# A change to a kernel

A Trainium2 kernel in Tile for eight cores. Each change is traced through the code before it is run; then its result is given, and at the end why.

## The inputs

From the reference program:

~~~python
kernel_name = 'mk_decoder_preln_d1_seqx_r8_b0f0e4'
~~~

The reference program's inputs, by name, type and shape, before any split over the cores:

~~~text
x: bfloat16 [64, 64, 128]
ctx_1024: bfloat16 [64, 64, 128]
L0_attn_Wv: bfloat16 [128, 128]
L0_attn_bv: bfloat16 [128]
L0_attn_Wo: bfloat16 [128, 128]
L0_attn_bo: bfloat16 [128]
L0_ffn_router_w: bfloat16 [7, 128]
L0_ffn_routing_bias: bfloat16 [7]
L0_ffn_sw1: bfloat16 [352, 128]
L0_ffn_sw2: bfloat16 [128, 352]
L0_ffn_sw3: bfloat16 [352, 128]
L0_ffn_ew1: bfloat16 [7, 352, 128]
L0_ffn_ew2: bfloat16 [7, 128, 352]
L0_ffn_ew3: bfloat16 [7, 352, 128]
~~~

## The kernel

This version passes the check below.

~~~python
import concourse.bass as bass
import concourse.tile as tile
from concourse import mybir
from concourse.libnrt import PhysicalAddress
from concourse.libnrt import get_dma_mask_from_physical, logical_to_physical_core_id
F32 = mybir.dt.float32
BF16 = mybir.dt.bfloat16
I32 = mybir.dt.int32
F16 = mybir.dt.float16
ACT = mybir.ActivationFunctionType
ALU = mybir.AluOpType
AX = mybir.AxisListType
ENG = mybir.EngineType
CORES = ("core_a", "core_b", "hbm")
def input_shard_spec():
    return {"x": (CORES, None, None), "ctx_1024": (CORES, None, None)}
def kernel(tc, ins, outs):
    nc = tc.nc
    with tc.sbuf_pool(name="sb", bufs=1) as sb, tc.sbuf_pool(name="fb", bufs=1) as fb, tc.psum_pool(name="ps", bufs=5) as psp, tc.psum_pool(name="pl", bufs=3) as plp, \
            nc.allow_non_contiguous_dma(reason="small weights"), nc.allow_low_precision(reason="bf16 data"):
        body(tc, nc, ins, outs, sb, fb, psp, plp)
def body(tc, nc, ins, outs, sb, fb, psp, plp):
    out = outs[0]
    I = 352
    NF = 8
    def ps(dt=F32):
        n = 512 if dt == F32 else 1024
        return psp.tile([128, n], dt, name="ps", tag="ps")
    def pl():
        return plp.tile([128, 512], F32, name="pl", tag="pl")
    xn = sb.tile([128, 4, 128], BF16, name="xn")
    x_v = ins["x"].rearrange("(c m x) q d -> c (x q) m d", c=2, m=2)
    nc.sync.dma_start(out=xn[:, 0:2, :], in_=x_v[0])
    nc.scalar.dma_start(out=xn[:, 2:4, :], in_=x_v[1])
    nc.scalar.preload_act_table_set("natural_log_exp_and_others")
    wvT = sb.tile([128, 128], BF16, name="wvT")
    nc.sync.dma_start_transpose(out=wvT[:], in_=ins["L0_attn_Wv"][:, :])
    woT = sb.tile([128, 128], BF16, name="woT")
    nc.sync.dma_start_transpose(out=woT[:], in_=ins["L0_attn_Wo"][:, :])
    ctxT = sb.tile([128, 512], BF16, name="ctxT")
    nc.sync.dma_start_transpose(out=ctxT[:], in_=ins["ctx_1024"].rearrange("b q d -> (b q) d"))
    ident = sb.tile([128, 128], BF16, name="ident")
    nc.vector.memset(ident[:], 1.0)
    mk = sb.tile([128, 4, 4], F32, name="mk")
    nc.vector.memset(mk[:], 1.0)
    nc.gpsimd.affine_select(out=ident[:], in_=ident[:], pattern=[[-1, 128]], base=0, channel_multiplier=1,
                            compare_op=ALU.is_equal, fill=0.0)
    nc.gpsimd.affine_select(out=mk[:], in_=mk[:], pattern=[[-32, 4], [-8, 4]], base=0, channel_multiplier=1,
                            compare_op=ALU.is_ge, fill=0.0)
    nc.gpsimd.affine_select(out=mk[:], in_=mk[:], pattern=[[32, 4], [8, 4]], base=7, channel_multiplier=-1,
                            compare_op=ALU.is_ge, fill=0.0)
    ones = sb.tile([1, 128], BF16, name="ones")
    nc.vector.memset(ones[:], 1.0)
    eps = sb.tile([128, 1], F32, name="eps")
    nc.vector.memset(eps[:], 1e-5)
    vbd = [sb.tile([128, 4, 16, 2, 9], BF16, name="vbd%d" % a) for a in range(2)]
    for a in range(2):
        nc.vector.memset(vbd[a][:], 0.0)
        for b2 in range(2):
            nc.vector.memset(vbd[a][64 * b2:64 * b2 + 64, :, :, b2, 8:9], 1.0)
    mask = sb.tile([128, 4], F32, name="mask")
    nc.vector.tensor_reduce(out=mask[:], in_=mk[:].rearrange("p g j -> p j g"), axis=AX.X, op=ALU.add)
    bv = sb.tile([128, 1], BF16, name="bv")
    nc.gpsimd.dma_start(out=bv[:], in_=ins["L0_attn_bv"].rearrange("(p o) -> p o", o=1))
    bvr = sb.tile([1, 128], BF16, name="bvr")
    nc.gpsimd.dma_start(out=bvr[:], in_=ins["L0_attn_bv"].rearrange("(o p) -> o p", o=1))
    xr = sb.tile([128, 2, 2, 128], BF16, name="xr")
    for c in range(2):
        for gh in range(2):
            for gp in range(2):
                q0 = 32 * gh + 16 * gp
                nc.gpsimd.dma_start(out=xr[64 * gp:64 * gp + 64, c, gh, :], in_=ins["x"][4 * c:4 * c + 4, q0:q0 + 16, :])
    wo_s = nc.dram_tensor("wo_s", [8, 16, 128], BF16)
    nc.gpsimd.dma_start(out=wo_s.rearrange("d l e -> l d e"), in_=woT[:])
    bo = sb.tile([128, 128], BF16, name="bo")
    nc.gpsimd.dma_start(out=bo[:], in_=ins["L0_attn_bo"].rearrange("(o p) -> o p", o=1).broadcast_to([128, 128]))
    cs = sb.tile([128, 4, 128], BF16, name="cs")
    c_v = ins["ctx_1024"].rearrange("(c m x) q d -> c m q x d", c=2, m=2)
    for c in range(2):
        for m in range(2):
            nc.gpsimd.dma_start(out=cs[64 * m:64 * m + 64, 2 * c:2 * c + 2, :], in_=c_v[c, m])
    wor = sb.tile([128, 16, 128], BF16, name="wor")
    nc.gpsimd.dma_start(out=wor[:].rearrange("p l e -> p (l e)"),
                      in_=wo_s.rearrange("d l e -> d (l e)").unsqueeze(0).broadcast_to([16, 8, 2048]))
    rwT = sb.tile([128, 7], BF16, name="rwT")
    nc.gpsimd.dma_start(out=rwT[:], in_=ins["L0_ffn_router_w"].rearrange("e c -> c e"))
    rb = sb.tile([128, 7], BF16, name="rb")
    nc.gpsimd.dma_start(out=rb[:], in_=ins["L0_ffn_routing_bias"].rearrange("(o e) -> o e", o=1).broadcast_to([128, 7]))
    xres = sb.tile([128, 2, 2, 128], F32, name="xres")
    nc.gpsimd.tensor_tensor(out=xres[:], in0=xr[:], in1=bo[:].unsqueeze(1).unsqueeze(1).broadcast_to([128, 2, 2, 128]), op=ALU.add)
    for b2 in range(2):
        s = slice(64 * b2, 64 * b2 + 64)
        nc.gpsimd.tensor_copy(out=vbd[1][s, :, :, b2, 0:8], in_=cs[s].rearrange("p r (h d) -> p r h d", d=8))
    perm = sb.tile([128, 2, 2, 128], BF16, name="perm")
    nc.gpsimd.memset(perm[:], 0.0)
    iv = ident[:].rearrange("p (g m x r) -> p m x g r", g=2, m=2, x=2)
    for gh in range(2):
        for m in range(2):
            nc.gpsimd.tensor_copy(out=perm[:, gh, m].rearrange("p (x h g r) -> p h x g r", x=2, h=2, g=2)[:, gh], in_=iv[:, m])
    CAP = 160
    NS = 7 * CAP
    iota = sb.tile([128, NS], F16, name="iota")
    nc.gpsimd.iota(iota[:], pattern=[[1, NS]], base=0, channel_multiplier=0, allow_small_or_imprecise_dtypes=True)
    pidx = sb.tile([128, 9], F32, name="pidx")
    nc.gpsimd.iota(pidx[:, 0:7], pattern=[[CAP, 7]], base=0, channel_multiplier=1, allow_small_or_imprecise_dtypes=True)
    for e in range(8):
        nc.gpsimd.iota(pidx[32 * (e % 4):32 * (e % 4) + 32, 7 + e // 4:8 + e // 4], pattern=[[0, 1]],
                       base=CAP * e + 128 if e < 7 else -64, channel_multiplier=1, allow_small_or_imprecise_dtypes=True)
    erow = sb.tile([1, 4, 7], BF16, name="erow")
    nc.gpsimd.iota(erow[:], pattern=[[0, 4], [CAP, 7]], base=0, channel_multiplier=0, allow_small_or_imprecise_dtypes=True)
    wrow = sb.tile([128, 7], F32, name="wrow")
    nc.gpsimd.iota(wrow[:], pattern=[[1, 7]], base=0, channel_multiplier=0, allow_small_or_imprecise_dtypes=True)
    nc.gpsimd.tensor_scalar(out=wrow[:], in0=wrow[:], scalar1=-2.0 ** -18, scalar2=None, op0=ALU.mult)
    rev = sb.tile([128, 7], F32, name="rev")
    nc.gpsimd.iota(rev[:], pattern=[[-1, 7]], base=7, channel_multiplier=0, allow_small_or_imprecise_dtypes=True)
    ltri = sb.tile([128, 128], BF16, name="ltri")
    nc.gpsimd.memset(ltri[:], 1.0)
    nc.gpsimd.affine_select(out=ltri[:], in_=ltri[:], pattern=[[1, 128]], base=-1, channel_multiplier=-1, compare_op=ALU.is_ge, fill=0.0)
    onesb = sb.tile([128, 128], BF16, name="onesb")
    nc.gpsimd.memset(onesb[:], 1.0)
    onesh = sb.tile([128, 128], F16, name="onesh")
    nc.gpsimd.memset(onesh[:], 1.0)
    identh = sb.tile([128, 128], F16, name="identh")
    nc.gpsimd.tensor_copy(out=identh[:], in_=ident[:])
    w1T = sb.tile([128, NF * I], BF16, name="w1T")
    w3T = sb.tile([128, NF * I], BF16, name="w3T")
    w2T = sb.tile([128, 3, NF, 128], BF16, name="w2T")
    ew1 = ins["L0_ffn_ew1"].rearrange("e i c -> (e i) c")
    ew3 = ins["L0_ffn_ew3"].rearrange("e i c -> (e i) c")
    ew2 = ins["L0_ffn_ew2"].rearrange("e c i -> (e c) i")
    T = nc.sync.dma_start_transpose
    T(out=w1T[:, 7 * I:], in_=ins["L0_ffn_sw1"][:, :])
    T(out=w3T[:, 7 * I:], in_=ins["L0_ffn_sw3"][:, :])
    T(out=w2T[:, 0:2, 7, :], in_=ins["L0_ffn_sw2"][:, 0:256])
    T(out=w2T[:, 2, 7, :], in_=ins["L0_ffn_sw2"][:, 224:352])
    T(out=w1T[:, :7 * I], in_=ew1)
    T(out=w3T[:, :7 * I], in_=ew3)
    T(out=w2T[:, 0:2, 0:7, :].rearrange("p k e c -> p k (e c)"), in_=ew2[:, 0:256])
    T(out=w2T[:, 2, 0:7, :].rearrange("p e c -> p (e c)"), in_=ew2[:, 224:352])
    def layernorm(xin, nt, tag):
        st = sb.tile([128, nt, 6], F32, name="st" + tag)
        mv = sb.tile([128, nt, 2], F32, name="mv" + tag)
        for i in range(nt):
            nc.vector.bn_stats(out=st[:, i, :], in_=xin[:, i, :])
        for i in range(nt):
            nc.vector.bn_aggr(out=mv[:, i, :], in_=st[:, i, :])
        lg = sb.tile([128, nt], F32, name="lg" + tag)
        rs = sb.tile([128, nt], F32, name="rs" + tag)
        nc.scalar.activation(out=lg[:], in_=mv[:, :, 1], func=ACT.Ln, bias=eps[:])
        nc.scalar.activation(out=rs[:], in_=lg[:], func=ACT.Exp, scale=-0.5)
        xl = sb.tile([128, nt, 128], BF16, name="xl" + tag)
        for i in range(nt):
            nc.vector.tensor_scalar(out=xl[:, i, :], in0=xin[:, i, :], scalar1=mv[:, i, 0:1], scalar2=rs[:, i:i + 1],
                                    op0=ALU.subtract, op1=ALU.mult)
        return xl
    def transposes(xl, nt):
        tp = ps(BF16)
        for i in range(nt):
            nc.tensor.transpose(tp[:, 128 * i:128 * i + 128], xl[:, i, :], ident[:])
        return tp
    rds = sb.tile([128, 4, 16, 2], F32, name="rds")
    def safe_scores(kT, k0, qm, c, tag):
        es = [sb.tile([128, 2, 4, 64], BF16, name="E%s%d%d" % (tag, c, g)) for g in range(4)]
        mx = sb.tile([128, 4, 2], F32, name="mx%s%d" % (tag, c))
        df = sb.tile([128, 4, 2, 64], F32, name="df%s%d" % (tag, c))
        pe = sb.tile([128, 4, 128], BF16, name="pe%s%d" % (tag, c))
        for g in range(4):
            r = slice(32 * g, 32 * g + 32)
            S = ps()
            Sv = S[:].rearrange("p (j m k) -> p j m k", j=4, m=2)
            for j in range(4):
                for m in range(2):
                    for X in range(2):
                        nc.tensor.matmul(Sv[64 * X:64 * X + 64, j, m, :], lhsT=qm[r, j, 2 * m + X, :], rhs=kT[r, k0(m, X):k0(m, X) + 64],
                                         start=True, stop=True)
            nc.vector.tensor_reduce(out=mx[:], in_=Sv, axis=AX.X, op=ALU.max)
            nc.vector.tensor_tensor(out=df[:], in0=Sv, in1=mx[:].unsqueeze(3).broadcast_to([128, 4, 2, 64]), op=ALU.subtract)
            nc.scalar.activation(out=pe[:], in_=df[:].rearrange("p j m k -> p j (m k)"), func=ACT.Exp, scale=8 ** -0.5)
            tp = ps(BF16)
            for j in range(4):
                nc.tensor.transpose(tp[:, 128 * j:128 * j + 128], pe[:, j, :], ident[:])
            for X in range(2):
                nc.vector.tensor_copy(out=es[g][:, X], in_=tp[:, 0:512].rearrange("p (j x q) -> p x j q", j=4, x=2)[:, X])
        return es
    def scores(kT, k0, qm, c, tag):
        S = [ps() for g in range(4)]
        for X in range(2):
            for m in range(2):
                for g in range(4):
                    r = slice(32 * g, 32 * g + 32)
                    nc.tensor.matmul(S[g][64 * m:64 * m + 64, 256 * X:256 * X + 256].rearrange("p (j q) -> p j q", j=4),
                                     lhsT=kT[r, k0(m, X):k0(m, X) + 64],
                                     rhs=qm[r, :, 2 * m + X, :], start=True, stop=True)
        es = []
        for g in range(4):
            e = sb.tile([128, 2, 4, 64], BF16, name="E%s%d%d" % (tag, c, g))
            nc.scalar.activation(out=e[:].rearrange("p a b c -> p (a b c)"), in_=S[g][:], func=ACT.Exp, scale=8 ** -0.5)
            es.append(e)
        return es
    def pv(es, v, c, tag, dt):
        O = ps()
        Ov = O[:, 0:288].rearrange("p (h b d) -> p h b d", h=16, b=2)
        for g in range(4):
            for j in range(4):
                for X in range(2):
                    nc.tensor.matmul(Ov[64 * X:64 * X + 64, 4 * g + j].rearrange("p b d -> p (b d)"), lhsT=es[g][:, X, j, :],
                                     rhs=v[:, 2 * c + X, 4 * g + j].rearrange("p b d -> p (b d)"), start=True, stop=True)
        rd = rds[:, 2 * (tag == "b") + c]
        nc.vector.reciprocal(out=rd, in_=Ov[:, :, :, 8])
        on = sb.tile([128, 2, 128], dt, name="on%s%d" % (tag, c))
        nc.vector.tensor_tensor(out=on[:].rearrange("p b (h d) -> p h b d", d=8), in0=Ov[:, :, :, 0:8],
                                in1=rd.unsqueeze(3).broadcast_to([128, 16, 2, 8]), op=ALU.mult)
        return on
    bvf = sb.tile([128, 1], F32, name="bvf")
    qkv = []
    for c in range(2):
        xl1 = layernorm(xn[:, 2 * c:2 * c + 2, :], 2, "a%d" % c)
        tp = transposes(xl1, 2)
        xlT = sb.tile([128, 256], BF16, name="xlT%d" % c)
        nc.scalar.copy(out=xlT[:], in_=tp[:, 0:256])
        if c == 0:
            nc.vector.tensor_copy(out=bvf[:], in_=bv[:])
        pp = ps()
        nc.tensor.matmul(pp[:, 0:256], lhsT=wvT[:], rhs=xlT[:], start=True, stop=True)
        pT = sb.tile([128, 256], BF16, name="pT%d" % c)
        nc.scalar.activation(out=pT[:], in_=pp[:, 0:256], func=ACT.Identity, bias=bvf[:])
        pm = sb.tile([128, 4, 4, 64], BF16, name="pm%d" % c)
        for j in range(4):
            nc.vector.tensor_scalar(out=pm[:, j].rearrange("p x q -> p (x q)"), in0=pT[:], scalar1=mask[:, j:j + 1], scalar2=None, op0=ALU.mult)
        qkv.append((xlT, pT, pm))
    x1 = [None] * 2
    x2 = [None] * 2
    xl3s = [None] * 2
    xl3T = sb.tile([128, 512], BF16, name="xl3T")
    last_pool = []
    def after(ins, name):
        tc.add_manual_dep(ins, name, mybir.DependencyInfo(mybir.DependencyClass.NoSync, mybir.DependencyReason.DATA), reason="order")
    def layer(c, scores):
        xlT, pT, pm = qkv[c]
        es1 = scores(pT, lambda m, X: 128 * m + 64 * X, pm, c, "a")
        vp = ps()
        for X in range(2):
            o = vp[:, 128 * X:128 * X + 128]
            for m in range(2):
                k0 = 128 * m + 64 * X
                nc.tensor.matmul(o[64 * m:64 * m + 64], lhsT=xlT[:, k0:k0 + 64], rhs=wvT[:], start=True, stop=False)
                nc.tensor.matmul(o[64 * m:64 * m + 64], lhsT=ones[:, 0:64], rhs=bvr[:], start=False, stop=True)
        for m in range(2):
            s = slice(64 * m, 64 * m + 64)
            nc.vector.tensor_copy(out=vbd[0][s, 2 * c:2 * c + 2, :, m, 0:8], in_=vp[s, 0:256].rearrange("p (r h d) -> p r h d", r=2, d=8))
        yield
        on = pv(es1, vbd[0], c, "a", BF16)
        yield
        tps = [transposes(on, 2) for i in range(2)]
        oTs = [sb.tile([128, 10, 4, 4, 4], BF16, name="oTv%d" % c), sb.tile([128, 6, 4, 4, 4], BF16, name="oTs%d" % c)]
        tl = [tp[:, 0:256].rearrange("p (z l) -> p l z", l=16) for tp in tps]
        for y in range(4):
            nc.vector.tensor_tensor(out=oTs[0][:, :, y], in0=tl[0][:, 0:10, 4 * y:4 * y + 4].unsqueeze(2).broadcast_to([128, 10, 4, 4]),
                                    in1=mask[:].unsqueeze(1).unsqueeze(3).broadcast_to([128, 10, 4, 4]), op=ALU.mult)
        for j in range(4):
            nc.scalar.mul(out=oTs[1][:, :, :, j, :], in_=tl[1][:, 10:16].rearrange("p l (y q) -> p l y q", y=4), mul=mask[:, j:j + 1])
        yield
        A = [ps() for g in range(2)]
        for l in range(16):
            for g in range(4):
                r = slice(32 * g, 32 * g + 32)
                p0 = 64 * (g % 2)
                nc.tensor.matmul(A[g // 2][p0:p0 + 64, 0:128], lhsT=oTs[l // 10][r, l % 10].rearrange("p y j q -> p (y j q)"), rhs=wor[r, l, :],
                                 start=l == 0, stop=l == 15)
        x1[c] = sb.tile([128, 2, 128], F32, name="x1%d" % c)
        for gh in range(2):
            nc.vector.tensor_tensor(out=x1[c][:, gh, :], in0=A[gh][:, 0:128], in1=xres[:, c, gh, :], op=ALU.add)
        hl = [sb.tile([128, 2, 128], BF16, name="hl%d%d" % (c, i)) for i in range(2)]
        nc.gpsimd.tensor_copy(out=hl[0][:], in_=x1[c][:])
        last_pool[:] = [nc.gpsimd.tensor_tensor(out=hl[1][:], in0=x1[c][:], in1=hl[0][:], op=ALU.subtract)]
        yield
        xl2 = layernorm(x1[c], 2, "b%d" % c)
        yield
        tps = [transposes(xl2, 2) for i in range(2 - c)]
        qm = sb.tile([128, 4, 4, 64], BF16, name="qm%d" % c)
        for j in (0, 2, 1, 3):
            o = qm[:, j].rearrange("p x (h r) -> p h x r", h=4)
            i = tps[(j // 2) * (c == 0)][:, 0:256].rearrange("p (h x r) -> p h x r", h=4, x=4)
            if j > 1 and c == 0:
                nc.scalar.mul(out=o, in_=i, mul=mask[:, j:j + 1])
            else:
                nc.vector.tensor_scalar(out=o, in0=i, scalar1=mask[:, j:j + 1], scalar2=None, op0=ALU.mult)
        es2 = (scores(ctxT, lambda m, X: 64 * (4 * c + 2 * m + X), qm, c, "b"))
        yield
        xp = pl()
        for m in range(2):
            for i in range(4):
                nc.tensor.matmul(xp[:, 128 * m:128 * m + 128], lhsT=perm[:, i % 2, m, :], rhs=hl[i // 2][:, i % 2, :], start=i == 0, stop=i == 3)
        yield
        on = pv(es2, vbd[1], c, "b", F32)
        x2[c] = sb.tile([128, 2, 128], F32, name="x2%d" % c)
        nc.vector.tensor_tensor(out=x2[c][:], in0=xp[:, 0:256].rearrange("p (m d) -> p m d", m=2), in1=on[:], op=ALU.add)
        yield
        xl3 = layernorm(x2[c], 2, "c%d" % c)
        xl3s[c] = xl3
        tp = transposes(xl3, 2)
        nc.vector.tensor_copy(out=xl3T[:, 256 * c:256 * c + 256], in_=tp[:, 0:256])
    pmax = sb.tile([128, 4], F32, name="pmax")
    oh = sb.tile([128, 4, 7], BF16, name="oh")
    def router():
        lg = sb.tile([128, 4, 7], F32, name="lgt")
        pr_ = sb.tile([128, 4, 7], F32, name="probs")
        eq = sb.tile([128, 4, 7], F32, name="eq")
        fst = sb.tile([128, 4], F32, name="fst")
        lp = ps()
        for i in range(4):
            nc.tensor.matmul(lp[:, 7 * i:7 * i + 7], lhsT=xl3T[:, 128 * i:128 * i + 128], rhs=rwT[:], start=True, stop=True)
        nc.vector.tensor_tensor(out=lg[:], in0=lp[:, 0:28].rearrange("p (t e) -> p t e", t=4),
                                in1=rb[:].unsqueeze(1).broadcast_to([128, 4, 7]), op=ALU.add)
        nc.vector.tensor_scalar(out=lg[:], in0=lg[:], scalar1=50.0, scalar2=-50.0, op0=ALU.min, op1=ALU.max)
        nc.scalar.activation(out=pr_[:], in_=lg[:], func=ACT.Tanh, scale=0.5)
        nc.vector.tensor_scalar(out=pr_[:], in0=pr_[:], scalar1=0.5, scalar2=0.5, op0=ALU.mult, op1=ALU.add)
        nc.vector.tensor_reduce(out=pmax[:], in_=pr_[:], axis=AX.X, op=ALU.max)
        nc.vector.tensor_tensor(out=eq[:], in0=pr_[:], in1=pmax[:].unsqueeze(2).broadcast_to([128, 4, 7]), op=ALU.is_equal)
        nc.vector.tensor_tensor(out=eq[:], in0=eq[:], in1=rev[:].unsqueeze(1).broadcast_to([128, 4, 7]), op=ALU.mult)
        nc.vector.tensor_reduce(out=fst[:], in_=eq[:], axis=AX.X, op=ALU.max)
        nc.vector.tensor_tensor(out=oh[:], in0=eq[:], in1=fst[:].unsqueeze(2).broadcast_to([128, 4, 7]), op=ALU.is_equal)
    xg = sb.tile([128, NS], BF16, name="xg")
    slot = sb.tile([128, 4], F32, name="slot")
    zmax = sb.tile([128, 4], F32, name="zmax")
    dg = sb.tile([128, 4, 128], F16, name="dg")
    pms = []
    xgps = []
    cums = []
    ohs = []
    eqs = []
    last_x = []
    cmx = sb.tile([128, 1], F32, name="cmx")
    csm = sb.tile([128, 1], F32, name="csm")
    def dispatch(c):
        lp = ps()
        for i in range(2):
            o = lp[:, 7 * i:7 * i + 7]
            nc.tensor.matmul(o, lhsT=xl3T[:, 256 * c + 128 * i:256 * c + 128 * i + 128], rhs=rwT[:], start=True, stop=False)
            nc.tensor.matmul(o, lhsT=ones[:], rhs=rb[0:1, :], start=False, stop=True)
        z = sb.tile([128, 2, 7], F32, name="z%d" % c)
        nc.vector.tensor_scalar(out=z[:], in0=lp[:, 0:14].rearrange("p (t e) -> p t e", t=2), scalar1=16.6, scalar2=-50.0,
                                op0=ALU.min, op1=ALU.max)
        nc.vector.tensor_tensor(out=z[:], in0=z[:], in1=wrow[:].unsqueeze(1).broadcast_to([128, 2, 7]), op=ALU.add)
        zm = zmax[:, 2 * c:2 * c + 2]
        nc.vector.tensor_reduce(out=zm, in_=z[:], axis=AX.X, op=ALU.max)
        ohc = oh[:, 2 * c:2 * c + 2, :]
        ohs_ = nc.vector.tensor_tensor(out=ohc, in0=z[:], in1=zm.unsqueeze(2).broadcast_to([128, 2, 7]), op=ALU.is_equal)
        ohs.append(ohs_.ins.name)
        cum = ps()
        cv = cum[:, 0:14].rearrange("p (t e) -> p t e", t=2)
        nc.tensor.matmul(cv, lhsT=ones[:], rhs=erow[:, 0:2, :], start=True, stop=False)
        for t in range(2 * c):
            nc.tensor.matmul(cv, lhsT=onesb[:], rhs=oh[:, t:t + 1, :].broadcast_to([128, 2, 7]), start=False, stop=False)
        nc.tensor.matmul(cv[:, 1:2], lhsT=onesb[:], rhs=oh[:, 2 * c:2 * c + 1, :], start=False, stop=False)
        cums.append(nc.tensor.matmul(cv, lhsT=ltri[:], rhs=ohc, start=False, stop=True).ins.name)
        if c == 1:
            for t in range(4):
                nc.tensor.matmul(cum[:, 64:71], lhsT=onesb[:], rhs=oh[:, t, :], start=t == 0, stop=t == 3)
        sl = sb.tile([128, 2, 7], F32, name="sl%d" % c)
        nc.vector.tensor_tensor(out=sl[:], in0=cv, in1=ohc, op=ALU.mult)
        nc.vector.tensor_reduce(out=slot[:, 2 * c:2 * c + 2], in_=sl[:], axis=AX.X, op=ALU.add)
        yield
        for t in (2 * c, 2 * c + 1):
            p_ = sb.tile([128, NS], BF16, name="pm_%d" % t)
            eq_ = nc.vector.tensor_scalar(out=p_[:], in0=iota[:], scalar1=slot[:, t:t + 1], scalar2=None, op0=ALU.is_equal)
            if t:
                after(eq_.ins, ohs[1])
            pms.append(p_)
            eqs.append(eq_.ins.name)
        if c == 1:
            nc.vector.tensor_reduce(out=cmx[:], in_=cum[:, 64:71], axis=AX.X, op=ALU.max)
            nc.vector.tensor_reduce(out=csm[:], in_=cum[:, 64:71], axis=AX.X, op=ALU.add)
        yield
        if c == 0:
            xgps.extend([pl(), pl()])
        for t in (2 * c, 2 * c + 1):
            for i in range(2):
                mm = nc.tensor.matmul(xgps[i][:], lhsT=xl3s[c][:, t % 2, :], rhs=pms[t][:, 512 * i:512 * i + 512], start=t == 0, stop=t == 3)
                if t + i:
                    after(mm.ins, cums[1])
                last_x[:] = [mm.ins.name]
        yield
        for t in (2 * c, 2 * c + 1):
            nc.scalar.mul(out=dg[:, t, :], in_=identh[:], mul=slot[:, t:t + 1])
    chunks = [layer(0, scores), layer(1, scores)]
    routes = [dispatch(0), dispatch(1)]
    for c in (0, 1, 0, 1, 0, 1, 0, 1, 0, 0, 1, 1, 0, 1, 0, 1, 0):
        next(chunks[c], 0)
    next(routes[0])
    gsh = [sb.tile([128, 512], BF16, name="g%d" % k) for k in range(3)]
    hs = {}
    def shared_mm(k, c):
        k0 = 7 * I + (0, 128, 224)[k]
        h = ps()
        cc = slice(256 * c, 256 * c + 256)
        ms = [nc.tensor.matmul(h[:, 0:256], lhsT=w1T[:, k0:k0 + 128], rhs=xl3T[:, cc], start=True, stop=True),
              nc.tensor.matmul(h[:, 256:512], lhsT=w3T[:, k0:k0 + 128], rhs=xl3T[:, cc], start=True, stop=True)]
        hs[k, c] = h
        return ms
    def shared_silu(k, c):
        s = sb.tile([128, 256], BF16, name="s%d%d" % (k, c))
        nc.scalar.activation(out=s[:], in_=hs[k, c][:, 0:256], func=ACT.Silu)
        hs[k, c] = (hs[k, c], s)
    def shared_g(k, c):
        h, s = hs[k, c]
        g = nc.vector.tensor_tensor(out=gsh[k][:, 256 * c:256 * c + 256], in0=s[:], in1=h[:, 256:512], op=ALU.mult)
        if c == 0:
            after(g.ins, eqs[3])
    shared_mm(0, 0)
    shared_mm(1, 0)
    assert next(chunks[1], 0) == 0
    tc.keep_in_program_order(nc.scalar.preload_act_table_set("silu_and_others"))
    next(routes[1])
    next(routes[0])
    next(routes[0])
    shared_silu(0, 0)
    shared_silu(1, 0)
    shared_mm(2, 0)
    shared_silu(2, 0)
    pool_mark = last_pool[0].ins.name
    after(nc.gpsimd.memset(w2T[0:32, 2, :, :], 0.0).ins, pool_mark)
    zero = sb.tile([128, 512], BF16, name="zero")
    nc.gpsimd.memset(zero[:], 0.0)
    next(routes[1])
    next(routes[1])
    nc.scalar.copy(out=xg[:, 0:512], in_=xgps[0][:])
    xgp = ps()
    for t in range(4):
        last_x[:] = [nc.tensor.matmul(xgp[:, 0:NS - 1024], lhsT=xl3s[t // 2][:, t % 2, :], rhs=pms[t][:, 1024:NS], start=t == 0, stop=t == 3).ins.name]
    nc.vector.tensor_copy(out=xg[:, 1024:NS], in_=xgp[:, 0:NS - 1024])
    for g in routes:
        next(g, 0)
    for k in range(3):
        shared_g(k, 0)
    ysb = sb.tile([128, 9, 128], BF16, name="ysb")
    nc.gpsimd.memset(ysb[96:128, 8, :], 0.0)
    yov = pl()
    ges = []
    last_h = []
    def hidden(e):
        h1 = ps()
        h3 = ps()
        for k in range(3):
            k0 = e * I + (0, 128, 224)[k]
            nc.tensor.matmul(h1[:, CAP * k:CAP * k + CAP], lhsT=w1T[:, k0:k0 + 128], rhs=xg[:, CAP * e:CAP * e + CAP], start=True, stop=True)
        for k in range(3):
            k0 = e * I + (0, 128, 224)[k]
            last_h[:] = [nc.tensor.matmul(h3[:, CAP * k:CAP * k + CAP], lhsT=w3T[:, k0:k0 + 128], rhs=xg[:, CAP * e:CAP * e + CAP], start=True, stop=True).ins.name]
        s = sb.tile([128, 3 * CAP], BF16, name="se%d" % e)
        nc.scalar.activation(out=s[:], in_=h1[:, 0:3 * CAP], func=ACT.Silu)
        g = sb.tile([128, 3, CAP], BF16, name="ge%d" % e)
        nc.vector.tensor_tensor(out=g[:].rearrange("p k n -> p (k n)"), in0=s[:], in1=h3[:, 0:3 * CAP], op=ALU.mult)
        ges.append(g)
    def down(e):
        y = ps()
        for k in range(3):
            last_h[:] = [nc.tensor.matmul(y[:, 0:128], lhsT=ges[e][:, k, 0:128], rhs=w2T[:, k, e, :], start=k == 0, stop=k == 2).ins.name]
        nc.scalar.copy(out=ysb[:, e, :], in_=y[:, 0:128])
    def overflow(i, n):
        prev = last_h[0]
        for k in range(3):
            for e in range(4 * i, 4 * i + n):
                o = 32 * (e % 4)
                after(nc.tensor.matmul(yov[o:o + 32, 128 * i:128 * i + 128], lhsT=ges[e][:, k, 128:160], rhs=w2T[:, k, e, :],
                                       start=k == 0, stop=k == 2).ins, prev)
        nc.vector.tensor_copy(out=ysb[0:32 * n, 7 + i, :], in_=yov[0:32 * n, 128 * i:128 * i + 128])
    srow = sb.tile([128, 512], F16, name="srow")
    pmT = sb.tile([128, 9, 512], BF16, name="pmT")
    pc = sb.tile([128, 4], F32, name="pc")
    tw = sb.tile([128, 4], F32, name="tw")
    rtw = sb.tile([128, 4], F32, name="rtw")
    csh = sb.tile([128, 4], F32, name="csh")
    pw = sb.tile([128, 4], F32, name="pw")
    acc = sb.tile([128, 4, 128], F32, name="acc")
    def slot_rows():
        srp = ps()
        nc.tensor.matmul(srp[:], lhsT=onesh[:], rhs=dg[:].rearrange("p t q -> p (t q)"), start=True, stop=True)
        nc.vector.tensor_copy(out=srow[:], in_=srp[:])
    def back(h, eng):
        return eng.tensor_scalar(out=pmT[:, h, :], in0=srow[:], scalar1=pidx[:, h:h + 1], scalar2=None, op0=ALU.is_equal).ins.name
    pfast = sb.tile([128, 4], F32, name="pfast")
    def weights(pmax):
        nc.vector.tensor_scalar(out=pc[:], in0=pmax[:], scalar1=1e-8, scalar2=1.0 - 1e-8, op0=ALU.max, op1=ALU.min)
        nc.vector.tensor_scalar(out=tw[:], in0=pc[:], scalar1=0.5, scalar2=1e-8, op0=ALU.add, op1=ALU.add)
        nc.vector.tensor_scalar(out=tw[:], in0=tw[:], scalar1=0.5, scalar2=2.0, op0=ALU.max, op1=ALU.min)
        nc.vector.reciprocal(out=rtw[:], in_=tw[:])
        nc.vector.tensor_scalar(out=csh[:], in0=rtw[:], scalar1=0.5, scalar2=None, op0=ALU.mult)
        nc.vector.tensor_tensor(out=pw[:], in0=pc[:], in1=rtw[:], op=ALU.mult)
    def sums():
        nc.scalar.activation(out=pfast[:], in_=zmax[:], func=ACT.Tanh, scale=0.5)
        nc.vector.tensor_scalar(out=pfast[:], in0=pfast[:], scalar1=0.5, scalar2=0.5, op0=ALU.mult, op1=ALU.add)
        weights(pfast)
    def shared_down():
        ysh = pl()
        for t in range(4):
            for k in range(3):
                nc.tensor.matmul(ysh[:, 128 * t:128 * t + 128], lhsT=gsh[k][:, 128 * t:128 * t + 128], rhs=w2T[:, k, 7, :],
                                 start=k == 0, stop=k == 2)
        return ysh
    def shared_add(ysh):
        for t in range(4):
            nc.scalar.mul(out=acc[:, t, :], in_=ysh[:, 128 * t:128 * t + 128], mul=csh[:, t:t + 1])
        for c in range(2):
            nc.gpsimd.tensor_tensor(out=acc[:, 2 * c:2 * c + 2, :], in0=acc[:, 2 * c:2 * c + 2, :], in1=x2[c][:], op=ALU.add)
    ok = sb.tile([128, 128], F32, name="ok")
    ok2 = sb.tile([128, 128], F32, name="ok2")
    okm = sb.tile([128, 1], F32, name="okm")
    okb = sb.tile([128, 1], BF16, name="okb")
    bad = sb.tile([1, 1], I32, name="bad")
    def check():
        nc.vector.tensor_scalar(out=csm[:], in0=csm[:], scalar1=512.0, scalar2=None, op0=ALU.is_equal)
        after(nc.vector.tensor_reduce(out=okm[:], in_=ok[:], axis=AX.X, op=ALU.min).ins, eqs[3])
        nc.vector.scalar_tensor_tensor(out=okb[:], in0=cmx[:], scalar=float(CAP), in1=okm[:], op0=ALU.is_le, op1=ALU.mult)
        nc.vector.tensor_tensor(out=okb[:], in0=okb[:], in1=csm[:], op=ALU.mult)
    def check_sum():
        tot = ps()
        after(nc.tensor.matmul(tot[0:1, 0:1], lhsT=okb[:], rhs=onesb[:, 0:1], start=True, stop=True).ins, last_h[0])
        nc.vector.tensor_scalar(out=bad[:], in0=tot[0:1, 0:1], scalar1=-1.0, scalar2=128.0, op0=ALU.mult, op1=ALU.add)
    slot_rows()
    hidden(0)
    nc.scalar.copy(out=xg[:, 512:1024], in_=xgps[1][:])
    yr = pl()
    nc.tensor.matmul(yr[:], lhsT=onesb[:], rhs=zero[:], start=True, stop=False)
    def scatter(h, t, last=False):
        nc.tensor.matmul(yr[:, 128 * t:128 * t + 128], lhsT=pmT[:, h, 128 * t:128 * t + 128], rhs=ysb[:, h, :], start=False, stop=last)
    hidden(1)
    back(7, nc.gpsimd)
    back(8, nc.gpsimd)
    back(6, nc.gpsimd)
    for k in range(3):
        after(shared_mm(k, 1)[0].ins, last_x[0])
        shared_silu(k, 1)
        shared_g(k, 1)
    rv = rds[:].rearrange("p a h m -> p (a h m)")
    nc.gpsimd.tensor_scalar(out=ok[:], in0=rv, scalar1=1e-30, scalar2=None, op0=ALU.is_gt)
    nc.gpsimd.tensor_scalar(out=ok2[:], in0=rv, scalar1=1e30, scalar2=None, op0=ALU.is_lt)
    nc.gpsimd.tensor_tensor(out=ok[:], in0=ok[:], in1=ok2[:], op=ALU.mult)
    down(0)
    ysh = shared_down()
    back(0, nc.vector)
    hidden(2)
    down(1)
    sums()
    shared_add(ysh)
    back(1, nc.vector)
    hidden(3)
    down(2)
    back(2, nc.vector)
    hidden(4)
    down(3)
    overflow(0, 4)
    back(3, nc.vector)
    hidden(5)
    down(4)
    check()
    back(4, nc.vector)
    hidden(6)
    check_sum()
    down(5)
    back(5, nc.vector)
    down(6)
    overflow(1, 3)
    for h in (0, 1, 2, 3, 4, 5, 7):
        for t in range(4):
            scatter(h, t)
    for t in range(4):
        for h in (8, 6):
            scatter(h, t, h == 6 and t == 3)
    mine = [sb.tile([128, 2, 128], BF16, name="mine%d" % c) for c in range(2)]
    flag = nc.values_load(bad[:], min_val=0, max_val=128)
    with tc.If(flag > 0, preferred_fallthrough_block=False):
        sb = fb
        chunks = [layer(c, safe_scores) for c in range(2)]
        for g in chunks:
            for _ in g:
                pass
        wts = sb.tile([128, 8, 4], F32, name="wts")
        router()
        weights(pmax)
        nc.vector.tensor_copy(out=wts[:, 7, :], in_=csh[:])
        nc.vector.tensor_tensor(out=wts[:, 0:7, :].rearrange("p e t -> p t e"), in0=oh[:], in1=pw[:].unsqueeze(2).broadcast_to([128, 4, 7]), op=ALU.mult)
        s = sb.tile([128, 512], BF16, name="s")
        g3 = sb.tile([128, 3, 512], BF16, name="g3")
        for c in range(2):
            nc.vector.tensor_copy(out=acc[:, 2 * c:2 * c + 2, :], in_=x2[c][:])
        for f in range(8):
            for k in range(3):
                k0 = f * I + (0, 128, 224)[k]
                h1 = ps()
                h3 = ps()
                nc.tensor.matmul(h1[:], lhsT=w1T[:, k0:k0 + 128], rhs=xl3T[:], start=True, stop=True)
                nc.tensor.matmul(h3[:], lhsT=w3T[:, k0:k0 + 128], rhs=xl3T[:], start=True, stop=True)
                nc.scalar.activation(out=s[:], in_=h1[:], func=ACT.Silu)
                nc.vector.tensor_tensor(out=g3[:, k, :], in0=s[:], in1=h3[:], op=ALU.mult)
            y = ps()
            for t in range(4):
                for k in range(3):
                    nc.tensor.matmul(y[:, 128 * t:128 * t + 128], lhsT=g3[:, k, 128 * t:128 * t + 128], rhs=w2T[:, k, f, :],
                                     start=k == 0, stop=k == 2)
            for t in range(4):
                nc.vector.scalar_tensor_tensor(out=acc[:, t, :], in0=y[:, 128 * t:128 * t + 128], scalar=wts[:, f, t:t + 1],
                                               in1=acc[:, t, :], op0=ALU.mult, op1=ALU.add)
        nc.vector.memset(pw[:], 0.0)
        nc.vector.memset(yr[:], 0.0)
    for t in range(4):
        nc.vector.scalar_tensor_tensor(out=mine[t // 2][:, t % 2, :], in0=yr[:, 128 * t:128 * t + 128], scalar=pw[:, t:t + 1],
                                       in1=acc[:, t, :], op0=ALU.mult, op1=ALU.add)
    recv = [nc.dram_tensor("recv%d" % c, [8, 256, 128], BF16) for c in range(2)]
    own = out.rearrange("(r c t x) q d -> r c (x q) t d", r=8, c=2, t=2)
    rest = out.rearrange("(r c b) q d -> c r (b q) d", r=8, c=2)
    with tc.collective(replica_groups=[list(range(8))], shared_outs=[recv[0][:, :, :], recv[1][:, :, :]], sems=2) as cc:
        for sig in cc.barrier_signals:
            after(sig, pool_mark)
        for arm in tc.SwitchCoreId([ENG.Pool, ENG.SP, ENG.Activation], n=128):
            rank = arm.logical % 8
            base = arm.logical - rank
            if rank:
                dst = PhysicalAddress.from_phys(logical_to_physical_core_id(base, arm.node_id_4))
                mask_ = get_dma_mask_from_physical(arm.pa.phys, dst.phys)
                for c in range(2):
                    cc.remote_dma(recv[c][rank].rearrange("(t p) d -> p t d", t=2), mine[c][:], remote_sem=cc.sems[c],
                                  pid=dst.pnc, routing_id=dst.rid, dma_engine_mask=mask_)
            else:
                n = 0
                for r in range(1, 8):
                    src = logical_to_physical_core_id(base + r, arm.node_id_4)
                    n += bin(get_dma_mask_from_physical(src, arm.pa.phys)).count("1")
                for c in range(2):
                    (nc.sync, nc.scalar)[c].dma_start(out=own[0, c], in_=mine[c][:])
                cc.wait_entry_barrier(synchronizes=[recv[0][:, :, :], recv[1][:, :, :]])
                for c in range(2):
                    cc.wait_inc(cc.sems[c], n, acquire=[recv[c][:, :, :]])
                    (nc.sync, nc.scalar)[c].dma_start(out=rest[c, 1:8], in_=recv[c][1:8])
~~~

## The check

Each version is built for the chip and then run in the instruction-level simulator with its race detector on. The run must end, and the outputs must be finite and agree with the reference within bounds. A version can fail by a data race, a semaphore race, a deadlock, NaN or inf, wrong values, a read of memory that it has not written, or a refusal by the build. The simulator fills memory that was never written with NaN and refuses most reads of bytes that still belong to an earlier tile. Tile gives a tile its slot at its first write; tiles of one tag take their slots in the order in which the code first writes them, while other ready work may be reordered; a deadlock over slots is found when the kernel is built.

## Change 1, to the kernel above

~~~diff
--- before.py
+++ after.py
@@ -517,14 +517,20 @@
         tot = ps()
         after(nc.tensor.matmul(tot[0:1, 0:1], lhsT=okb[:], rhs=onesb[:, 0:1], start=True, stop=True).ins, last_h[0])
         nc.vector.tensor_scalar(out=bad[:], in0=tot[0:1, 0:1], scalar1=-1.0, scalar2=128.0, op0=ALU.mult, op1=ALU.add)
+    rv = rds[:].rearrange("p a h m -> p (a h m)")
+    nc.gpsimd.tensor_scalar(out=ok[:], in0=rv, scalar1=1e-30, scalar2=None, op0=ALU.is_gt)
+    nc.gpsimd.tensor_scalar(out=ok2[:], in0=rv, scalar1=1e30, scalar2=None, op0=ALU.is_lt)
+    nc.gpsimd.tensor_tensor(out=ok[:], in0=ok[:], in1=ok2[:], op=ALU.mult)
+    sums()
+    check()
     slot_rows()
     hidden(0)
     nc.scalar.copy(out=xg[:, 512:1024], in_=xgps[1][:])
     yr = pl()
-    nc.tensor.matmul(yr[:], lhsT=onesb[:], rhs=zero[:], start=True, stop=False)
     def scatter(h, t, last=False):
         nc.tensor.matmul(yr[:, 128 * t:128 * t + 128], lhsT=pmT[:, h, 128 * t:128 * t + 128], rhs=ysb[:, h, :], start=False, stop=last)
     hidden(1)
+    after(nc.tensor.matmul(yr[:], lhsT=onesb[:], rhs=zero[:], start=True, stop=False).ins, last_h[0])
     back(7, nc.gpsimd)
     back(8, nc.gpsimd)
     back(6, nc.gpsimd)
@@ -532,16 +538,11 @@
         after(shared_mm(k, 1)[0].ins, last_x[0])
         shared_silu(k, 1)
         shared_g(k, 1)
-    rv = rds[:].rearrange("p a h m -> p (a h m)")
-    nc.gpsimd.tensor_scalar(out=ok[:], in0=rv, scalar1=1e-30, scalar2=None, op0=ALU.is_gt)
-    nc.gpsimd.tensor_scalar(out=ok2[:], in0=rv, scalar1=1e30, scalar2=None, op0=ALU.is_lt)
-    nc.gpsimd.tensor_tensor(out=ok[:], in0=ok[:], in1=ok2[:], op=ALU.mult)
     down(0)
     ysh = shared_down()
     back(0, nc.vector)
     hidden(2)
     down(1)
-    sums()
     shared_add(ysh)
     back(1, nc.vector)
     hidden(3)
@@ -553,7 +554,6 @@
     back(3, nc.vector)
     hidden(5)
     down(4)
-    check()
     back(4, nc.vector)
     hidden(6)
     check_sum()
~~~

### Trace

1. The hunks, in order.
 - Hunk 1 adds, before `slot_rows()`, the Pool ops writing `ok`, `ok2` from `rds`, then `sums()` (ScalarE Tanh of `zmax`, VectorE ops on `pfast`, `pc`, `tw`, `rtw`, `csh`, `pw`) and `check()` (`csm`, `okm`, `okb`).
 - The zeroing matmul on `yr` (tag `pl`) leaves its place before `scatter`.
 - It returns after `hidden(1)`, with a manual order edge from `last_h[0]`.
 - Hunks 2 to 4 delete the old `rv`/`ok`, `sums()` and `check()` sites.

2. Names at the moved calls. `sums()` uses `pfast`, `zmax` and `weights`; all are defined above the new site, as are `ok`, `ok2`, `okm`, `okb`, `bad`. `eqs[3]` in `check()` needs four entries: `dispatch(0)` and `dispatch(1)` each append two in the second segment, and `routes[1]` has been advanced past it by `next(routes[1])`, twice. The index exists.

3. Who writes what the moved reads need? `rds` is written by `nc.vector.reciprocal(out=rd, ...)` in `pv`, for indices 0 to 3 over both chunks and tags. The loop over `chunks` plus `assert next(chunks[1], 0) == 0` finishes both layers earlier. Index `2 * (tag == "b") + c` covers 0, 1, 2, 3, so all of `rds` is written. `zmax` is written per chunk in the first segment of `dispatch`, both run. `cmx` and `csm` are written in the second segment with `c == 1`. These are closed by program order.

4. Does a later writer clobber a moved result? `csm` is rewritten in place only by `check()`. `okb` is read by `check_sum()`, still later. `csh` is read by `shared_add`, `pw` by the final combine. `weights(pmax)` runs only inside the If. No intervening write exists.

5. Operand legality: Pool reads `rds` and `ok`, both SBUF; `pfast` and `zmax` are SBUF. No dtype changes. `okb` stays BF16, under `allow_low_precision`.

6. Does the manual edge in `check()` form a cycle? `after(okm reduce, eqs[3])` orders the reduction behind `eqs[3]`, an earlier VectorE instruction. `shared_g(k, 0)` carries the same edge. Both point backwards in program order.

7. Slots of tag `pl` (3). First writes in order: `xp` of layer 0, `xp` of layer 1, `xgps[0]`, `xgps[1]`, then `yov`, `yr`, `ysh`. `yov = pl()` is called early but first written in `overflow(0, 4)`. Before the change the first writes ahead of the If run `xp0, xp1, xgps0, xgps1, yr, ysh, yov`. After it: `yr` is written after `hidden(1)`, still before `shared_down()`. The order is unchanged. Is `yr` able to get a slot? At its write, `xp0` and `xp1` are released by the `x2` adds and `xgps[0]` by the copy to `xg[:, 0:512]`; `xgps[1]` takes one reclaimed slot. `yr` takes another, `ysh` a third, and `yov` waits for `xgps[1]` or the like. Live later: `yr`, `ysh`, `yov`: three.

8. Could the edge from `last_h[0]` deadlock? After `hidden(1)`, `last_h[0]` names the third `h3` matmul of expert 1. It reads `xg[:, 160:320]`, covered by `xg[:, 0:512]` from `xgps[0]`, and writes a `ps` slot. Nothing in it depends on `yr`. Both are on TensorE, so the edge is a same-engine NoSync one, like the edge in `overflow`.

9. Tag `ps` order: `slot_rows` (`srp`), `hidden(0)` two, `hidden(1)` two, `shared_mm(k,1)`, and so on. The moved calls allocate no PSUM: `sums()` and `check()` write SBUF only; `check_sum()` stays put. The sequence of first writes is unchanged.

10. Accumulation in `yr`. The zeroing matmul with `start=True` covers all 512 columns on 128 partitions; the Trainium skill's PSUM page says such a matmul clears the bits of the bank and later ones without the flag accumulate. The first `scatter` comes after `down(6)`, so it still follows, on one queue and through the same tile. `zero` was memset by Pool earlier. Scatter is merely a def before it.

11. Activation tables. `Tanh` in `sums()` now precedes `hidden(0)`'s Silu, after the preload of `silu_and_others` and Silu work. The Trainium skill's ScalarE page says a missing function is normally covered by a compiler pass inserting a load. Tanh already ran between Silus before, and no manual preload sits between the old and new sites.

12. Wait on Pool: `ok` now precedes `back(7)`, `back(8)`, `back(6)`. Those need `srow` from VectorE. `check()`'s reduction on VectorE waits for Pool's `ok`, and Pool's `ok` needs only `rds`, so no cycle arises: Pool's work just before it in the code is the `w2T` and `zero` memsets and `ysb`, none of which waits on later VectorE work. The `acc` adds on Pool come later.

13. Every dependency of the moved work lies behind its new place, and slot order is retained. The riskiest access is `yr`'s later zero write; `shared_down()` following it and the first `scatter` after `down(6)` close it. The forecast is a pass, with residual risk in slot scheduling.

Verdict before the run: it passes the check (chance of passing: 93 in 100).

### Result

The version passed the check.

## Why change 1 passed

A near version read memory that it had not written, or went out of bounds:

~~~text
concourse.bass_interp.WorkerFailure: Worker process crashed during simulation: 1 (exit code 1), 2 (exit code 1), 3 (exit code 1), 4 (exit code 1), 5 (exit code 1), 6 (exit code 1), 7 (exit code 1), 8 (exit code 1)
Worker 1 raised RuntimeError: Attempt to read data for sbuf tensor ok_944 (id: 145) accessed memory that's uninitialized
(The other workers' errors are in this exception's `raised`, and on stderr.)
~~~

From that version to this one:

~~~diff
--- before.py
+++ after.py
@@ -518,4 +518,8 @@
         after(nc.tensor.matmul(tot[0:1, 0:1], lhsT=okb[:], rhs=onesb[:, 0:1], start=True, stop=True).ins, last_h[0])
         nc.vector.tensor_scalar(out=bad[:], in0=tot[0:1, 0:1], scalar1=-1.0, scalar2=128.0, op0=ALU.mult, op1=ALU.add)
+    rv = rds[:].rearrange("p a h m -> p (a h m)")
+    nc.gpsimd.tensor_scalar(out=ok[:], in0=rv, scalar1=1e-30, scalar2=None, op0=ALU.is_gt)
+    nc.gpsimd.tensor_scalar(out=ok2[:], in0=rv, scalar1=1e30, scalar2=None, op0=ALU.is_lt)
+    nc.gpsimd.tensor_tensor(out=ok[:], in0=ok[:], in1=ok2[:], op=ALU.mult)
     sums()
     check()
@@ -535,8 +539,4 @@
         shared_silu(k, 1)
         shared_g(k, 1)
-    rv = rds[:].rearrange("p a h m -> p (a h m)")
-    nc.gpsimd.tensor_scalar(out=ok[:], in0=rv, scalar1=1e-30, scalar2=None, op0=ALU.is_gt)
-    nc.gpsimd.tensor_scalar(out=ok2[:], in0=rv, scalar1=1e30, scalar2=None, op0=ALU.is_lt)
-    nc.gpsimd.tensor_tensor(out=ok[:], in0=ok[:], in1=ok2[:], op=ALU.mult)
     down(0)
     ysh = shared_down()
~~~

The most breakable place is `check()`. It runs `nc.vector.tensor_reduce(out=okm[:], in_=ok[:], ...)`, and this change calls it before `slot_rows()`. What keeps it right is that the three Pool instructions writing `ok` and `ok2` moved too and stand ahead of it; `nc.gpsimd.tensor_tensor(out=ok[:], ...)` is the last writer.

The near version had `sums()` and `check()` at the new place but left those three writers after the `shared_g(k, 1)` loop. Program order then has the reduction reading `ok` before any write. Tile builds dependencies from the accesses in the order traced, so it cannot make a read wait for a writer that comes after it. The message names `ok_944` as uninitialized, and the near version's only difference from this one is the place of these lines.

The other inputs are in place: both `layer` generators have finished, so all four rows of `rds` are written; `zmax`, `cmx` and `csm` come from `dispatch` segments already run. In the passing kernel before the change, the writers stood before `down(0)` and `check()` after `down(4)`. The moved zeroing of `yr` still precedes `shared_down()` and every `scatter`. The deciding rule, write before first read, is the check's own and is confirmed by the message.

The trace in hindsight. The forecast was right. Step 12 decided it: "`check()`'s reduction on VectorE waits for Pool's `ok`", which holds because the writers now precede it. Step 3, which asks who writes the moved reads, lists `rds`, `zmax`, `cmx` and `csm` but not `ok`, the tensor the near version broke.

Step 1 is false in "Hunks 2 to 4 delete": the change has three hunks, the second removing the old `ok` writers and `sums()`, the third `check()`. Step 7's opening list, which puts `yov` before `yr`, is the order of the `pl()` calls and not of first writes; the sentences after it give the order of first writes correctly.

The pass settles the slot order in step 7 and the manual edges in steps 6 and 8 for this build. Step 11's table load rests on the compiler pass and is not settled for a chip; not run there.

To carry over. When a call to a helper such as `check()` is moved earlier, list every tensor its body reads and confirm each one's writer stands before the new call; Tile orders a read only after writers already traced.
